# A change to a kernel

A Trainium2 kernel in raw Bass. Each change is traced through the code before it is run; then its result is given, and at the end why.

## The inputs

The reference program's inputs, by name, type and shape:

~~~text
x: float32 [16, 256, 512]
ctx_2048: float32 [16, 256, 512]
L0_attn_qkv_w: float32 [3072, 512]
L0_attn_qkv_b: float32 [3072]
L0_attn_out_w: float32 [512, 2048]
L0_attn_out_b: float32 [512]
L0_attn_sinks: float32 [32]
L0_xattn_ssm_kernel: float32 [32, 512]
L0_xattn_D: float32 [32]
L0_ffn_factors: float32 [8, 512, 512]
L0_ffn_bias: float32 [512]
~~~

## The kernel

This version passes the check below. Parts that the changes do not touch are left out, as marked.

~~~python
import math
from contextlib import ExitStack
import numpy as np
import concourse.bass as bass
from concourse import mybir
F32 = mybir.dt.float32
F32R = mybir.dt.float32r
ALU = mybir.AluOpType
ACT = mybir.ActivationFunctionType
AX = mybir.AxisListType
P = 128
B, T, D = 16, 256, 512
NT = T // P
KD = D // P
HD = 64
NKV, QM = 8, 4
NH = NKV * QM
GS = NKV // 2
GW = (QM + 2) * HD
# ... lines 20 to 22 left out
CHUNK = 2 * (QM + 2) * HD
EPS = 1e-5
SK = P + T
# ... lines 26 to 30 left out
NY = BG * NPAIR
# ... lines 32 to 50 left out
    before = np.where(k <= q, MASKED, 0.0)
# ... lines 52 to 57 left out
def attention_part(nc, x, wqkv, bqkv, wout, bout, sinks, rope, masks, ident, factors, ssm_pad, dcoef,
# ... lines 59 to 62 left out
    with ExitStack() as ctx:
        def sb(name, shape, dt=F32):
            return ctx.enter_context(nc.sbuf_tensor(name, shape, dt))
        def ps(name):
            return ctx.enter_context(nc.psum_tensor(name, [P, 512], F32))
        def sem(name):
            return ctx.enter_context(nc.semaphore(name))
        wh = sb("wh", [P, GS, KD, GW], F32R)
        wl = sb("wl", [P, GS, KD, GW], F32R)
        woh = sb("woh", [P, GS, 2, D], F32R)
        wol = sb("wol", [P, GS, 2, D], F32R)
        bias_sb = sb("bias_sb", [P, GS, GW])
        bo_sb = sb("bo_sb", [P, D])
        sink_sb = sb("sink_sb", [P, NH])
        rope_sb = sb("rope_sb", [P, NT, 2, HD])
        mask_sb = sb("mask_sb", [P, SK])
# ... lines 79 to 86 stand in the diff
        rstd = sb("rstd", [P, NT])
        mhalf = sb("mhalf", [P, NT])
        qk = sb("qk", [P, 2, QM + 1, HD])
        m1 = sb("m1", [P, 2, QM + 1, HD])
# ... lines 91 to 97 stand in the diff
        sk = sb("sk", [P, 4, 2 * NT])
        es = sb("es", [P, 4, 2 * NT])
        pT = sb("pT", [P, 2, 2, SK])
        den = sb("den", [P, 2 * NT])
        rden = sb("rden", [P, 2 * NT])
        o_sb = sb("o_sb", [P, 2, NT, QM, HD])
        oTh = sb("oTh", [P, 2, NT, 2, P], F32R)
        oTl = sb("oTl", [P, 2, NT, 2, P], F32R)
        xb = sb("xb", [P, NT, D])
        x1 = sb("x1", [P, NT, D])
        work = sb("work", [P, 3 * CHUNK])
# ... lines 109 to 112 left out
        ve2 = sb("ve2", [P, NT])
        rs2 = sb("rs2", [P, NT])
        tap0 = sb("tap0", [CH, 2])
        wP = ps("wP")
        tP = ps("tP")
        sP = [ps("sP0"), ps("sP1")]
        pP = ps("pP")
        vP = ps("vP")
        oP = [ps("oP0"), ps("oP1")]
# ... lines 122 to 126 left out
        hi_done = sem("hi_done")
# ... lines 128 to 135 left out
        x_landed = sem("x_landed")
# ... lines 137 to 140 left out
        ve_ready = sem("ve_ready")
        rstd_ready = sem("rstd_ready")
        xn_ready = sem("xn_ready")
        xt_done = sem("xt_done")
        xt_hi = sem("xt_hi")
        xt_lo = sem("xt_lo")
# ... lines 147 to 157 stand in the diff
        sk_ready = sem("sk_ready")
# ... lines 159 to 166 stand in the diff
        o_ready = sem("o_ready")
        ot_done = sem("ot_done")
        ot_hi = sem("ot_hi")
        ot_lo = sem("ot_lo")
        out_done = sem("out_done")
        xb_ready = sem("xb_ready")
        x1_ready = sem("x1_ready")
        ln2_chain = sem("ln2_chain")
        ve2_ready = sem("ve2_ready")
        rs2_ready = sem("rs2_ready")
        x1n_ready = sem("x1n_ready")
        x1t_done = sem("x1t_done")
        x1t_evac = sem("x1t_evac")
# ... lines 180 to 183 left out
        NM, HM = 2 * B // 2, B // 2
        def chunks(gs):
            return [("qkv", g, i) for g in gs for i in range(2)] + [("out", g, i) for g in gs for i in range(2)]
        first_chunks, second_chunks = chunks(range(GS)), chunks(range(GS, NKV))
        NF = len(first_chunks)
        def raw_of(c):
            kind, g, i = c
            if kind == "qkv":
                return wqkv[:, i * 2:i * 2 + 2, g, :], 2 * GW
            return wout[:, 2 * g + i, :], D
        def placed(c, w, wo):
            kind, g, i = c
# ... lines 196 to 201 stand in the diff
            eng.wait_ge(s, value)
        class Body:
            def __init__(self, m, sweep, number=None):
                self.m, self.sweep, self.number = m, sweep, number
                self.first = number == 0
                self.drain = number == NM
                self.joint = number == HM
            def here(self, p, lag):
                n = p - lag
                return not (self.first and n < 0) and not (self.drain and n >= 0)
            def old_sweep(self):
                return 0 if self.joint else self.sweep
        def bodies(eng, body):
            body(Body(0, 0, 0))
            body(Body(1, 0, 1))
            with eng.Fori(2, HM - 1) as m:
                body(Body(m, 0))
            body(Body(HM - 1, 0, HM - 1))
            body(Body(HM, 1, HM))
            body(Body(HM + 1, 1, HM + 1))
            with eng.Fori(HM + 2, NM - 1) as m:
# ... lines 223 to 228 stand in the diff
        def _(sp):
            sp.dma_start(x_in[:], rows(x, 0)).then_inc(x_landed, 16)
            sp.dma_start(id_sb[:], ident).then_inc(id_in, 16)
            def load_raw(n, c):
                src, width = raw_of(c)
                dst = work[:, (n % 3) * CHUNK:(n % 3) * CHUNK + width]
                if c[0] == "qkv":
                    dst = dst.rearrange("p (c n) -> p c n", c=2)
                sp.dma_start(dst, src).then_inc(raw_in[n % 3], 16)
            for n, c in enumerate(first_chunks):
                if n == 2:
                    sp.dma_start(bias_sb[:].rearrange("p g n -> p (g n)"), bqkv[0:GS * GW].partition_broadcast(P)).then_inc(c_in, 16)
                    sp.dma_start(rope_sb[:].rearrange("p t a d -> p t (a d)"), rope).then_inc(c_in, 16)
                if n == 4:
# ... lines 243 to 248 stand in the diff
            sp.dma_start(tap0[:, 0:1], ssm_pad[:, P - 1:P], allow_slow_non_contiguous=True).then_inc(tap_in, 16)
            sp.dma_start(tap0[:, 1:2], dcoef).then_inc(tap_in, 16)
            sp.dma_start(pad_dram, ssm_pad).then_inc(tap_in, 16)
            sp.dma_start(xb[:], rows(x, 0)).then_inc(xb_landed, 16)
            def split_loads(n):
                sp.wait_ge(lo_done, NF + n)
                load_raw(3 * (NF + n), second_chunks[n])
            def split_stores(n):
                kind, g, i = second_chunks[n]
                width = raw_of(second_chunks[n])[1]
                dst = (wq_dram if kind == "qkv" else wo_dram)[g - GS]
                sp.wait_ge(hi_done, NF + n + 1)
                sp.wait_ge(lo_done, NF + n + 1)
                for part in range(2):
                    sp.dma_start(dst[part][:, i * width:(i + 1) * width],
                                 work[:, (part + 1) * CHUNK:(part + 1) * CHUNK + width]).then_inc(spill, 16)
# ... lines 265 to 287 stand in the diff
                    sp.wait_ge(x1_ready, 4 * m - 2 + 2 * a)
                    sp.dma_start(rows(x1_dram if y.old_sweep() else part_dram, b), x1[:]).then_inc(x1_stored, 16)
                    if not (y.drain and a == 1):
                        nb = b + 1
                        late = y.old_sweep() == 1
                        if y.joint and a == 1:
                            nb, late = 0, True
                        if late:
                            sp.wait_ge(x1_stored, 16 * (2 * m - B + a))
                        sp.dma_start(xb[:], rows(part_dram if late else x, nb)).then_inc(xb_landed, 16)
                    if y.old_sweep():
                        sp.wait_ge(x1t_evac, 4 * m - 2 + 2 * a - 2 * B)
                        sp.dma_start(q2_dram[b], x1T).then_inc(x1t_stored, 16)
            bodies(sp, body)
            sp.wait_ge(x1_stored, 16 * 2 * B)
            sp.wait_ge(x1t_stored, 16 * B)
            sp.wait_ge(tap_out, 16)
# ... lines 305 to 319 stand in the diff
                last.then_inc(xt_done, 1)
            def qkv(y, p, j):
                h = 16 * y.m + 2 * p + j
# ... lines 323 to 332 stand in the diff
                wait(pe, qk_ready, h)
                wait(pe, v_ready, h)
# ... lines 335 to 358 stand in the diff
                last.then_inc(qt_done, 1)
# ... lines 360 to 381 stand in the diff
            def pv(y, u, j):
# ... lines 383 to 390 stand in the diff
                for a in range(2):
                    o = vP[:, a * P * 2:a * P * 2 + HD + 1]
                    pe.matmul(o, pT[:, s, a, 0:P], vu[:, 0, :], start=True, stop=True)
                    o = vP[:, a * P * 2 + P:a * P * 2 + P + HD + 1]
                    pe.matmul(o, pT[:, s, a, P:2 * P], vu[:, 0, :], start=True, stop=False)
                    last = pe.matmul(o, pT[:, s, a, 2 * P:3 * P], vu[:, 1, :], start=False, stop=True)
                last.then_inc(pv_done, 1)
# ... lines 398 to 408 stand in the diff
                                            o_sb[:, p % 2, t, 2 * c:2 * c + 2, :].rearrange("p a d -> p (a d)"), id_sb[:])
                last.then_inc(ot_done, 1)
# ... lines 411 to 424 stand in the diff
                    pe.wait_ge(wo_in[g], 32)
                if g == 0:
                    wait(pe, x1_ready, 4 * y.m + 2 * ((p - 5) // 4) - 1 + j)
                steps = [(oTh, woh), (oTl, woh), (oTh, wol)]
                for c in range(2):
                    for n, (a, w) in enumerate(steps):
                        last = pe.matmul(oP[j][:], a[:, (p - 5) % 2, j, c, :], w[:, g, c, :],
                                         start=(g == 0 and c == 0 and n == 0), stop=(g == GS - 1 and c == 1 and n == 2))
# ... lines 433 to 475 stand in the diff
            def split_high(n, src, dst):
                act.copy(dst, src).then_inc(hi_done, 1)
            def second_high(n):
                width = raw_of(second_chunks[n])[1]
                act.wait_ge(raw_in[0], 16 * ((NF + 2) // 3 + n + 1))
                wait(act, spill, 32 * n)
                if n == 0:
                    act.wait_ge(lo_done, NF)
                split_high(n, work[:, 0:width], work[:, CHUNK:CHUNK + width].bitcast(F32R))
            def reload(g):
                act.wait_ge(qkv_done, 16 * (HM - 1) + 2 * (4 + g) + 2)
                act.wait_ge(v_ready, 16 * (HM - 1) + 2 * (4 + g) + 2)
                act.wait_ge(spill, 32 * len(second_chunks))
                act.dma_start(wh[:, g].rearrange("p c n -> p (c n)").bitcast(F32), wq_dram[g, 0]).then_inc(w_in[g], 16)
                act.dma_start(wl[:, g].rearrange("p c n -> p (c n)").bitcast(F32), wq_dram[g, 1]).then_inc(w_in[g], 16)
                act.dma_start(bias_sb[:, g], bqkv[(GS + g) * GW:(GS + g + 1) * GW].partition_broadcast(P)).then_inc(w_in[g], 16)
            def reload_out(g):
# ... lines 493 to 508 stand in the diff
                act.wait_ge(nm_ready, h + 1)
                for a in range(2):
                    for t in range(NT):
                        cols = slice(t * P, P + 2 * t * P)
                        last = act.activation(pr[:, s, a, cols], pr[:, s, a, cols], ACT.Exp,
                                              bias=nm[:, s, 2 * a + t:2 * a + t + 1], scale=SM_SCALE)
                    last.then_inc(exp_done, 1)
# ... lines 516 to 526 stand in the diff
                wait(act, out_done, 2 * u - 2)
                act.copy(oTh[:, p % 2].rearrange("p t c n -> p (t c n)"), tP[:, 0:512]).then_inc(ot_hi, 1)
            def x1_evac(y, p, j):
                n = 4 * y.m - 4 + 2 * (p // 4) - 2 * B + j
# ... lines 531 to 559 stand in the diff
                        reload(3)
                    if y.joint and 2 <= p < 6:
                        reload_out(p - 2)
            bodies(act, body)
        @block.gpsimd
        def _(pool):
            pool.memset(mhalf[:], -0.5).then_inc(mhalf_set, 1)
            pool.memset(vv[:, :, :, HD:HD + 1], 1.0).then_inc(ones_set, 1)
            pool.wait_ge(mhalf_set, 1)
# ... lines 569 to 596 stand in the diff
                            last = pool.tensor_tensor(xb[:, t, :], xb[:, t, :], bo_sb[:], ALU.add)
                        last.then_inc(xb_ready, 1)
                    if y.first:
                        if p > 0:
                            pool.wait_ge(f_in, 16 * p)
                            pool.dma_start(fsum[:], factors[p], accum_op=ALU.add, max_dma_last_dim=4 * D).then_inc(f_in, 16)
                        else:
                            pool.dma_start(fsum[:], factors[0]).then_inc(f_in, 16)
                    if y.first and p == 7:
# ... lines 606 to 610 left out
        def _(dve):
            def layernorm_start(src, st, mvv, ve, chain, n, ready):
                for t in range(NT):
                    last = dve.bn_stats(st[:, t, :], src[:, t, :])
                last.then_inc(chain, 1)
                wait_apart(dve, passed, (chain, n + 1))
                for t in range(NT):
                    last = dve.bn_aggr(mvv[:, t, :], st[:, t, :])
                last.then_inc(chain, 1)
                dve.wait_ge(chain, n + 2)
                dve.tensor_scalar(ve[:], mvv[:, :, 1], EPS, None, ALU.add).then_inc(ready, 1)
            def layernorm_end(dst, src, mvv, rs, done):
                for t in range(NT):
                    dve.tensor_scalar(dst[:, t, :], src[:, t, :], mvv[:, t, 0:1], rs[:, t:t + 1],
                                      ALU.subtract, ALU.mult).then_inc(done, 1)
            def ln1_start(v):
                dve.wait_ge(x_landed, 16 * v + 16)
                layernorm_start(x_in, stats, mv, veps, ln_chain, 2 * v, ve_ready)
            def ln1_end(v):
# ... lines 630 to 641 stand in the diff
                wait(dve, out_done, 2 * u - 2)
                dve.tensor_tensor(oTl[:, p % 2].rearrange("p t c n -> p (t c n)"), tP[:, 0:512],
                                  oTh[:, p % 2].rearrange("p t c n -> p (t c n)").bitcast(F32), ALU.subtract).then_inc(ot_lo, 1)
            def qkv_evac(y, p, j):
# ... lines 646 to 677 stand in the diff
                wait_apart(dve, passed, (mask_landed, 16), (s_done, h + 1), (pt_done, 2 * (h - 3)), (es_ready, h - 3))
                for a in range(2):
                    for t in range(NT):
                        cols = slice(t * P, P + 2 * t * P)
                        last = dve.tensor_tensor_reduce(pr[:, s, a, cols], sP[a][:, cols], mask_sb[:, cols], 1.0, -3.0e38,
                                                        ALU.add, ALU.max, mx[:, s, 2 * a + t:2 * a + t + 1])
                last.then_inc(masked, 1)
                dve.wait_ge(masked, h + 1)
                dve.tensor_scalar(nm[:, s, :], mx[:, s, :], -SM_SCALE, None, ALU.mult).then_inc(nm_ready, 1)
# ... lines 687 to 691 left out
            def normalise(y, u, j):
# ... lines 693 to 697 left out
                dve.tensor_tensor(den[:].unsqueeze(2), v4[:, :, HD:HD + 1], es[:, s, :].unsqueeze(2), ALU.add).then_inc(den_ready, 1)
# ... lines 699 to 702 left out
                    wait(dve, ot_done, 8 * y.m + u - 1)
                dve.tensor_tensor(o_sb[:, u % 2, :, 2 * j:2 * j + 2, :].rearrange("p t a d -> p a t d"),
# ... lines 705 to 722 stand in the diff
                v = 2 * y.m - 2 + a - B
                dve.wait_ge(rs2_ready, v + 1)
                wait(dve, x1t_done, 2 * v)
                layernorm_end(x1n, x1, mv2, rs2, x1n_ready)
# ... lines 727 to 739 stand in the diff
                width = raw_of(second_chunks[n])[1]
                dve.wait_ge(hi_done, NF + n + 1)
                dve.tensor_tensor(work[:, 2 * CHUNK:2 * CHUNK + width].bitcast(F32R), work[:, 0:width],
                                  work[:, CHUNK:CHUNK + width], ALU.subtract).then_inc(lo_done, 1)
# ... lines 744 to 778 stand in the diff
        def sb(name, shape):
            return ctx.enter_context(nc.sbuf_tensor(name, shape, F32))
        def sem(name):
            return ctx.enter_context(nc.semaphore(name))
        kk = sb("kk", [P, 2, KD, 12, BG])
        tap = sb("tap", [P, 2, D])
        kv = sb("kv", [P, 2, KD, NY])
        qs = sb("qs", [P, 2, KD, 12, BG])
# ... lines 787 to 809 left out
        def wait(eng, s, value):
            if isinstance(value, int) and value <= 0:
                return
            eng.wait_ge(s, value)
# ... lines 814 to 825 left out
        def _(pool):
            def body(u, h, bg, s):
# ... lines 828 to 830 left out
                k0 = kk[:, s, :, 0:8, :].rearrange("p c i b -> p c (i b)")
# ... lines 832 to 866 left out
        def _(pe):
            def body(u, h, bg, s):
# ... lines 869 to 871 left out
                for d in range(KD):
                    for c in range(d, KD):
                        last = pe.matmul(y[:, s, c, 0:NY], tap[:, s, d * P:(d + 1) * P], kv[:, s, c - d, :],
# ... lines 875 to 904 left out
def mix_part(nc, x1_dram, big, bias, ident, fsum, out):
    NV = B * NT
    with ExitStack() as ctx:
        def sb(name, shape):
            return ctx.enter_context(nc.sbuf_tensor(name, shape, F32))
        def sem(name):
            return ctx.enter_context(nc.semaphore(name))
# ... lines 912 to 946 left out
        def wait(eng, s, value):
            if isinstance(value, int) and value <= 0:
                return
            eng.wait_ge(s, value)
# ... lines 951 to 975 left out
        def _(act):
# ... lines 977 to 983 left out
            rows = out.rearrange("b (t p) d -> (b t) p d", p=P)
# ... lines 985 to 1007 left out
        def _(pe):
            pe.wait_ge(const_in, 32)
            def body(v, w):
                t, m = w % 2, w // 2
                if has(v, 0):
                    pe.wait_ge(staged[m], 4 * (v - w) + 16)
                    wait(pe, x2_ready, v - 1)
                    for c in range(KD):
                        last = pe.transpose(aP[t][:, c * P:(c + 1) * P], stage[:, m, c, t * P:(t + 1) * P], id3[:])
# ... lines 1017 to 1057 left out
def decoder_layer(nc, x, ctxt, wqkv, bqkv, wout, bout, sinks, ssm_pad, dcoef, factors, bias, rope, masks, ident, out):
# ... lines 1059 to 1061 left out
    with nc.sbuf_tensor("fsum", [P, KD, D], F32) as fsum:
# ... lines 1063 to 1104 left out
~~~

## The check

Each version is built for the chip and then run in the instruction-level simulator with its race detector on. The run must end, and the outputs must be finite and agree with the reference within bounds. A version can fail by a data race, a semaphore race, a deadlock, NaN or inf, wrong values, a read of memory that it has not written, or a refusal by the build. The simulator fills memory that was never written with NaN and refuses most reads of bytes that still belong to an earlier tile.

## Change 1, to the kernel above

~~~diff
--- before.py
+++ after.py
@@ -79,8 +79,8 @@
         id_sb = sb("id_sb", [P, P])
         x_in = sb("x_in", [P, NT, D])
         xn = sb("xn", [P, NT, D])
-        xTh = sb("xTh", [P, NT, KD, P], F32R)
-        xTl = sb("xTl", [P, NT, KD, P], F32R)
+        xTh = sb("xTh", [P, 2, NT, KD, P], F32R)
+        xTl = sb("xTl", [P, 2, NT, KD, P], F32R)
         stats = sb("stats", [P, NT, 6])
         mv = sb("mv", [P, NT, 2])
         veps = sb("veps", [P, NT])
@@ -91,7 +91,8 @@
         m2 = sb("m2", [P, 2, QM + 1, HD])
         qr = sb("qr", [P, 2, QM + 2, HD])
         vv = sb("vv", [P, NKV, NT, HD + 1])
-        qT = sb("qT", [P, 2, 3, T])
+        qTh = sb("qTh", [P, 2, 3, T], F32R)
+        qTl = sb("qTl", [P, 2, 3, T], F32R)
         pr = sb("pr", [P, 4, 2, SK])
         mx = sb("mx", [P, 4, 2 * NT])
         nm = sb("nm", [P, 4, 2 * NT])
@@ -147,11 +148,11 @@
         qkv_done = sem("qkv_done")
         qk_ready = sem("qk_ready")
         v_ready = sem("v_ready")
-        m1_ready = sem("m1_ready")
-        m2_ready = sem("m2_ready")
+        m_ready = sem("m_ready")
         qr_ready = sem("qr_ready")
         qt_done = sem("qt_done")
-        qt_evac = sem("qt_evac")
+        qt_hi = sem("qt_hi")
+        qt_lo = sem("qt_lo")
         s_done = sem("s_done")
         masked = sem("masked")
         nm_ready = sem("nm_ready")
@@ -159,8 +160,7 @@
         exp_done = sem("exp_done")
         es_ready = sem("es_ready")
         pt_done = sem("pt_done")
-        pt_evac0 = sem("pt_evac0")
-        pt_evac1 = sem("pt_evac1")
+        pt_evac = sem("pt_evac")
         pv_done = sem("pv_done")
         den_ready = sem("den_ready")
         rden_ready = sem("rden_ready")
@@ -196,6 +196,13 @@
             if kind == "qkv":
                 return w[:, g % GS, i * 2:i * 2 + 2, :].rearrange("p c n -> p (c n)")
             return wo[:, g % GS, i, :]
+        FIRST_PEELED = 4
+        def first_of(k):
+            return range(min(FIRST_PEELED + 2 * k, NF), min(FIRST_PEELED + 2 * k + 2, NF))
+        def second_step(n):
+            return divmod((NF - FIRST_PEELED) // 2 + n, 16)
+        def second_of(number, k):
+            return [n for n in range(len(second_chunks)) if second_step(n) == (number, k)]
         def wait(eng, s, value):
             if isinstance(value, int) and value <= 0:
                 return
@@ -223,6 +230,8 @@
                 body(Body(m, 1))
             body(Body(NM - 1, 1, NM - 1))
             body(Body(NM, 1, NM))
+        def x_next(y, p, j):
+            return p % 4 in (1, 2) and j == 0 and not (y.drain or y.number == NM - 1 and p >= 4)
         def rows(a, b):
             return a[b].rearrange("(t p) d -> p t d", p=P)
         @block.sync
@@ -243,6 +252,9 @@
                     sp.dma_start(mask_sb[:], masks).then_inc(mask_landed, 16)
                     sp.dma_start(sink_sb[:], sinks.partition_broadcast(P)).then_inc(c_in, 16)
                     sp.dma_start(bo_sb[:], bout.partition_broadcast(P)).then_inc(c_in, 16)
+                if n == 6:
+                    sp.wait_ge(xn_ready, 2)
+                    sp.dma_start(x_in[:], rows(x, 1)).then_inc(x_landed, 16)
                 if n >= 3:
                     sp.wait_ge(lo_done, n - 2)
                 load_raw(n, c)
@@ -265,23 +277,25 @@
             def body(y):
                 m = y.m
                 if y.first:
-                    sp.wait_ge(xn_ready, 2)
-                    sp.dma_start(x_in[:], rows(x, 1)).then_inc(x_landed, 16)
-                    for n in range(len(second_chunks)):
+                    sp.wait_ge(xn_ready, 4)
+                    sp.dma_start(x_in[:], rows(x, 2)).then_inc(x_landed, 16)
+                for n in range(len(second_chunks)):
+                    if y.number == second_step(n)[0]:
                         split_loads(n)
                         split_stores(n)
-                        if n == 9:
-                            sp.wait_ge(xn_ready, 4)
-                            sp.dma_start(x_in[:], rows(x, 2)).then_inc(x_landed, 16)
+                if y.first:
+                    sp.wait_ge(xn_ready, 6)
+                    sp.dma_start(x_in[:], rows(x, 3)).then_inc(x_landed, 16)
+                    return
+                if y.number == 1:
                     sp.wait_ge(tap_added, 1)
                     sp.wait_ge(tap_in, 48)
                     sp.dma_start(pad_dram[:, P - 1:P], tap0[:, 0:1], allow_slow_non_contiguous=True).then_inc(tap_out, 16)
-                    return
                 for a in range(2):
                     b = 2 * m + a + 1 - B * y.sweep
                     if y.number == HM - 1 and a == 1:
                         b = 0
-                    if not (y.drain or y.number == NM - 1 and a == 1):
+                    if not (y.drain or y.number == NM - 1 and a == 1 or y.number == 1 and a == 0):
                         sp.wait_ge(xn_ready, 4 * m + 2 * a + 2)
                         sp.dma_start(x_in[:], rows(x, b)).then_inc(x_landed, 16)
                     b = 2 * m - 2 + a - B * y.old_sweep()
@@ -305,15 +319,37 @@
         @block.tensor
         def _(pe):
             pe.wait_ge(id_in, 16)
-            def x_transposes(y, p, j):
-                v = 2 * y.m + p // 4
-                wait(pe, qt_evac, 16 * y.m + 2 * p - 2 + j)
-                if j == 0:
-                    wait(pe, ot_hi, 8 * y.m + p - 4)
-                    wait(pe, ot_lo, 8 * y.m + p - 4)
-                if y.first and p == 0 and j == 1:
-                    pe.wait_ge(xt_hi, 1)
-                    pe.wait_ge(xt_lo, 1)
+            def tp_free(y, p, j, slot):
+                w = 2 * y.m + p // 4
+                r = p % 4
+                last = slot == "last"
+                q_uses = 16 * NM if y.drain and p > 0 else 16 * y.m + 2 * (p - 1) + j + last
+                o_uses = 8 * NM if y.drain and p >= 4 else 8 * y.m + p - 4
+                x_uses = 2 * (w + 1) + [0, not (j == 0), 1 + (j == 1), 2][r]
+                if r == 1 and j == 0 or r == 2 and j == 0:
+                    x_uses = 2 * (w + 1) + r - 1
+                if y.number in (NM - 1, NM):
+                    x_uses = 4 * B if y.drain or p >= 4 else x_uses
+                x1_uses = 2 * (w - 2 - B) + (0 if r < 3 or j == 0 else 1 if slot == "first" else 2)
+                if y.first or y.drain or y.joint or y.number == NM - 1:
+                    wait(pe, qt_lo, q_uses)
+                    wait(pe, ot_lo, o_uses)
+                    wait(pe, xt_lo, x_uses)
+                    if y.old_sweep():
+                        wait(pe, x1t_evac, x1_uses)
+                elif slot == "last":
+                    pe.wait_ge(qt_lo, q_uses)
+                elif slot == "first":
+                    pe.wait_ge(x1t_evac, x1_uses)
+                elif j == 0:
+                    pe.wait_ge(ot_lo, o_uses)
+                elif r in (1, 2):
+                    pe.wait_ge(xt_lo, x_uses)
+                elif r == 3 and y.old_sweep():
+                    pe.wait_ge(x1t_evac, x1_uses)
+                else:
+                    pe.wait_ge(qt_lo, q_uses)
+            def x_transposes(v, j):
                 pe.wait_ge(xn_ready, 2 * v + j + 1)
                 for c in range(KD):
                     last = pe.transpose(tP[:, c * P:(c + 1) * P], xn[:, j, c * P:(c + 1) * P], id_sb[:])
@@ -323,10 +359,8 @@
                 v = 2 * y.m + p // 4
                 g = p % GS
                 if p % 4 == 0:
-                    pe.wait_ge(xt_hi, 2 * v + j + 1)
                     pe.wait_ge(xt_lo, 2 * v + j + 1)
                 if y.first and p < GS:
-                    pe.wait_ge(hi_done, 2 * p + 2)
                     pe.wait_ge(lo_done, 2 * p + 2)
                 if y.joint and p < GS:
                     pe.wait_ge(w_in[p], 48)
@@ -335,24 +369,13 @@
                 steps = [(xTh, wh), (xTl, wh), (xTh, wl)]
                 for c in range(KD):
                     for n, (a, w) in enumerate(steps):
-                        last = pe.matmul(wP[:, 0:GW], a[:, j, c, :], w[:, g, c, :],
+                        last = pe.matmul(wP[:, 0:GW], a[:, p // 4, j, c, :], w[:, g, c, :],
                                          start=(c == 0 and n == 0), stop=(c == KD - 1 and n == 2))
                 last.then_inc(qkv_done, 1)
             def q_transposes(y, p, j):
                 h = 16 * y.m + 2 * (p - 1) + j
                 pe.wait_ge(qr_ready, h + 1)
-                wait(pe, qt_evac, h)
-                if p % 4 == 0 and not y.drain:
-                    pe.wait_ge(xt_hi, 4 * y.m + p // 2 + j + 1)
-                    pe.wait_ge(xt_lo, 4 * y.m + p // 2 + j + 1)
-                if j == 0:
-                    wait(pe, ot_hi, 8 * y.m + p - 4)
-                    wait(pe, ot_lo, 8 * y.m + p - 4)
-                if y.old_sweep():
-                    if p % 4 == 3 and j == 0:
-                        pe.wait_ge(x1t_evac, 4 * y.m - 2 * B - 2 + 2 * (p // 4))
-                    if p % 4 == 2 and j == 1:
-                        pe.wait_ge(x1t_evac, 4 * y.m - 2 * B - 3 + 2 * (p // 4))
+                tp_free(y, p, j, "middle")
                 for c in range(3):
                     last = pe.transpose(tP[:, c * P:(c + 1) * P],
                                         qr[:, j, 2 * c:2 * c + 2, :].rearrange("p a d -> p (a d)"), id_sb[:])
@@ -360,22 +383,20 @@
             def scores(y, p, j):
                 h = 16 * y.m + 2 * (p - 2) + j
                 s = p % 2
-                pe.wait_ge(qt_evac, h - j + 2)
+                pe.wait_ge(qt_lo, h - j + 2)
                 wait(pe, masked, h)
                 for t in range(NT):
                     for a in range(2):
                         r = slice(a * HD, a * HD + HD)
                         k0 = t * P
-                        last = pe.matmul(sP[a][:, k0:P + 2 * k0], qT[r, s, j, t * P:(t + 1) * P],
-                                         qT[r, s, 2, 0:(t + 1) * P], start=True, stop=True)
+                        for n, (q, k) in enumerate([(qTh, qTh), (qTl, qTh), (qTh, qTl)]):
+                            last = pe.matmul(sP[a][:, k0:P + 2 * k0], q[r, s, j, t * P:(t + 1) * P],
+                                             k[r, s, 2, 0:(t + 1) * P], start=(n == 0), stop=(n == 2))
                 last.then_inc(s_done, 1)
             def p_transposes(y, p, j, a):
                 h = 16 * y.m + 2 * (p - 3) + j
                 pe.wait_ge(exp_done, 2 * h + a + 1)
-                if a == 0:
-                    wait(pe, pt_evac1, h)
-                else:
-                    pe.wait_ge(pt_evac0, h + 1)
+                wait(pe, pt_evac, 2 * h + a)
                 for c in range(3):
                     last = pe.transpose(pP[:, c * P:(c + 1) * P], pr[:, (2 * p + 2 + j) % 4, a, c * P:(c + 1) * P], id_sb[:])
                 last.then_inc(pt_done, 1)
@@ -383,8 +404,7 @@
                 h = 16 * y.m + 2 * u + j
                 s = j % 2
                 vu = vv[:, u % NKV]
-                pe.wait_ge(pt_evac0, h + 1)
-                pe.wait_ge(pt_evac1, h + 1)
+                pe.wait_ge(pt_evac, 2 * h + 2)
                 pe.wait_ge(v_ready, h - j + 2)
                 pe.wait_ge(ones_set, 1)
                 wait(pe, o_ready, h)
@@ -398,11 +418,7 @@
             def o_transposes(y, p):
                 u = 8 * y.m + p - 4
                 pe.wait_ge(o_ready, 2 * u + 2)
-                pe.wait_ge(qt_evac, 16 * NM if y.drain else 2 * u + 8)
-                wait(pe, ot_hi, u)
-                wait(pe, ot_lo, u)
-                if y.drain and p == 3:
-                    pe.wait_ge(x1t_evac, 4 * y.m - 2 * B - 2)
+                tp_free(y, p, 1, "last")
                 for t in range(NT):
                     for c in range(2):
                         last = pe.transpose(tP[:, (2 * t + c) * P:(2 * t + c + 1) * P],
@@ -411,14 +427,11 @@
             def out_projection(y, p, j):
                 u = 8 * y.m + p - 5
                 g = (p - 5) % GS
-                pe.wait_ge(ot_hi, u + 1)
                 pe.wait_ge(ot_lo, u + 1)
                 if y.first:
                     pe.wait_ge(lo_done, 2 * GS + 2 * (p - 5) + 2)
-                    pe.wait_ge(hi_done, 2 * GS + 2 * (p - 5) + 2)
                 if y.number == 1 and p == 0:
                     pe.wait_ge(lo_done, NF)
-                    pe.wait_ge(hi_done, NF)
                 if y.joint and p >= 5:
                     pe.wait_ge(wo_in[g], 32)
                 if y.number == HM + 1 and p == 0:
@@ -433,43 +446,40 @@
                 last.then_inc(out_done, 1)
             def x1_transposes(y, p, j):
                 pe.wait_ge(x1n_ready, 4 * y.m - 4 + 2 * (p // 4) - 2 * B + j + 1)
-                u = 8 * NM if y.drain and p >= 4 else 8 * y.m + p - 4 + j
-                if not y.drain:
-                    pe.wait_ge(qt_evac, 16 * y.m + 2 * p - 1 + j)
-                pe.wait_ge(ot_hi, u)
-                pe.wait_ge(ot_lo, u)
-                if j == 1:
-                    pe.wait_ge(x1t_evac, 4 * y.m - 4 + 2 * (p // 4) - 2 * B + 1)
+                tp_free(y, p, j, "first" if j else "last")
                 for c in range(KD):
                     last = pe.transpose(tP[:, c * P:(c + 1) * P], x1n[:, j, c * P:(c + 1) * P], id_sb[:])
                 last.then_inc(x1t_done, 1)
+            x_transposes(0, 0)
+            pe.wait_ge(xt_lo, 1)
+            x_transposes(0, 1)
             def body(y):
                 for p in range(8):
                     for j in range(2):
-                        fresh = p % 4 == 0 and not y.drain
-                        if fresh:
-                            x_transposes(y, p, j)
                         if y.here(p, 3):
                             p_transposes(y, p, j, 0)
-                        if not fresh and not y.drain:
+                        if not y.drain:
                             qkv(y, p, j)
+                        if p % 4 == 3 and j == 1 and y.old_sweep():
+                            x1_transposes(y, p, j)
                         if y.here(p, 3):
                             p_transposes(y, p, j, 1)
                         if y.here(p, 1):
                             q_transposes(y, p, j)
                         if y.here(p, 2):
                             scores(y, p, j)
+                        if x_next(y, p, j):
+                            tp_free(y, p, j, "last")
+                            x_transposes(2 * y.m + p // 4 + 1, p % 4 - 1)
+                        if p % 4 == 3 and j == 0 and y.old_sweep():
+                            x1_transposes(y, p, j)
+                        if j == 1 and y.here(p, 4):
+                            o_transposes(y, p)
                         u, jj = (p - 4, 1) if j == 0 else (p - 3, 0)
                         if y.here(u, 0):
                             pv(y, u, jj)
-                        if fresh:
-                            qkv(y, p, j)
-                        if j == 1 and y.here(p, 4):
-                            o_transposes(y, p)
                         if y.here(p, 5):
                             out_projection(y, p, j)
-                        if p % 4 == 2 and y.old_sweep():
-                            x1_transposes(y, p, j)
             bodies(pe, body)
         @block.scalar
         def _(act):
@@ -493,16 +503,16 @@
                 act.wait_ge(out_done, 16 * (HM - 1) + 2 * (4 + g) + 2)
                 act.dma_start(woh[:, g].rearrange("p c n -> p (c n)").bitcast(F32), wo_dram[g, 0]).then_inc(wo_in[g], 16)
                 act.dma_start(wol[:, g].rearrange("p c n -> p (c n)").bitcast(F32), wo_dram[g, 1]).then_inc(wo_in[g], 16)
-            def x_high(y, p, j):
-                act.wait_ge(xt_done, 4 * y.m + p // 2 + j + 1)
-                wait(act, qkv_done, 16 * y.m + 2 * p - 1 + j)
-                act.copy(xTh[:, j], tP[:, 0:D].rearrange("p (c t) -> p c t", c=KD)).then_inc(xt_hi, 1)
+            def x_high(v, s, j):
+                act.wait_ge(xt_done, 2 * v + j + 1)
+                wait(act, qkv_done, 8 * v - 8)
+                act.copy(xTh[:, s, j], tP[:, 0:D].rearrange("p (c t) -> p c t", c=KD)).then_inc(xt_hi, 1)
             def q_evac(y, p, j):
                 h = 16 * y.m + 2 * (p - 1) + j
                 act.wait_ge(qt_done, h + 1)
                 wait(act, s_done, h - j - 2)
-                act.copy(qT[:, (p - 1) % 2, :, j * P:(j + 1) * P],
-                         tP[:, 0:3 * P].rearrange("p (c t) -> p c t", c=3)).then_inc(qt_evac, 1)
+                act.copy(qTh[:, (p - 1) % 2, :, j * P:(j + 1) * P],
+                         tP[:, 0:3 * P].rearrange("p (c t) -> p c t", c=3)).then_inc(qt_hi, 1)
             def exps(y, p, j):
                 h = 16 * y.m + 2 * (p - 2) + j
                 s = (2 * p + j) % 4
@@ -516,11 +526,12 @@
                 act.wait_ge(sk_ready, h + 1)
                 wait(act, den_ready, h - 3)
                 act.activation(es[:, s, :], sk[:, s, :], ACT.Exp).then_inc(es_ready, 1)
-            def p_evac(y, p, j):
+            def p_evac(y, p, j, a):
                 h = 16 * y.m + 2 * (p - 3) + j
-                act.wait_ge(pt_done, 2 * h + 1)
-                wait(act, pv_done, h - 1)
-                act.copy(pT[:, j, 0, :], pP[:, 0:SK]).then_inc(pt_evac0, 1)
+                act.wait_ge(pt_done, 2 * h + a + 1)
+                if a == 0:
+                    wait(act, pv_done, h - 1)
+                act.copy(pT[:, j, a, :], pP[:, 0:SK]).then_inc(pt_evac, 1)
             def o_high(y, p):
                 u = 8 * y.m + p - 4
                 act.wait_ge(ot_done, u + 1)
@@ -531,29 +542,38 @@
                 act.wait_ge(x1t_done, n + 1)
                 wait(act, x1t_stored, 8 * (n - j))
                 act.copy(x1T[:, :, j * P:(j + 1) * P], tP[:, 0:D].rearrange("p (c t) -> p c t", c=KD)).then_inc(x1t_evac, 1)
-            for n, c in enumerate(first_chunks):
+            def first_high(n):
+                width = raw_of(first_chunks[n])[1]
                 act.wait_ge(raw_in[n % 3], 16 * (n // 3 + 1))
-                width = raw_of(c)[1]
-                split_high(n, work[:, (n % 3) * CHUNK:(n % 3) * CHUNK + width], placed(c, wh, woh))
-                if n == 1:
-                    x_high(Body(0, 0, 0), 0, 0)
+                split_high(n, work[:, (n % 3) * CHUNK:(n % 3) * CHUNK + width], placed(first_chunks[n], wh, woh))
+            for n in range(FIRST_PEELED):
+                first_high(n)
+                if n < NT:
+                    x_high(0, 0, n)
             def body(y):
                 for p in range(8):
                     for j in range(2):
-                        if p % 4 == 0 and not y.drain and not (y.first and p == 0 and j == 0):
-                            x_high(y, p, j)
                         if y.here(p, 3):
-                            p_evac(y, p, j)
+                            p_evac(y, p, j, 0)
+                        if p % 4 == 3 and j == 1 and y.old_sweep():
+                            x1_evac(y, p, j)
+                        if y.here(p, 3):
+                            p_evac(y, p, j, 1)
                         if y.here(p, 1):
                             q_evac(y, p, j)
+                        if x_next(y, p, j):
+                            x_high(2 * y.m + p // 4 + 1, (p // 4 + 1) % 2, p % 4 - 1)
+                        if p % 4 == 3 and j == 0 and y.old_sweep():
+                            x1_evac(y, p, j)
+                        if j == 1 and y.here(p, 4):
+                            o_high(y, p)
                         if y.here(p, 2):
                             exps(y, p, j)
-                        if j == 1 and y.here(p, 4):
-                            o_high(y, p)
-                        if p % 4 == 2 and y.old_sweep():
-                            x1_evac(y, p, j)
                         if y.first:
-                            second_high(2 * p + j)
+                            for n in first_of(2 * p + j):
+                                first_high(n)
+                        for n in second_of(y.number, 2 * p + j):
+                            second_high(n)
                     if y.number == HM - 1 and p >= 5:
                         reload(p - 5)
                     if y.joint and p == 0:
@@ -569,28 +589,29 @@
             def power(src, dst, ready, done, n):
                 pool.wait_ge(ready, n)
                 pool.tensor_tensor(dst[:], src[:], mhalf[:], ALU.pow).then_inc(done, 1)
-            def sin_part(y, p, j):
+            def cos_sin_parts(y, p, j):
                 h = 16 * y.m + 2 * p + j
                 pool.wait_ge(qk_ready, h + 1)
                 wait(pool, qr_ready, h - 1)
+                pool.tensor_tensor(m1[:, j], qk[:, j], rope_sb[:, j, 0:1, :].broadcast_to([P, QM + 1, HD]), ALU.mult)
                 half = HD // 2
                 for s in range(2):
                     d, o = s * half, (1 - s) * half
                     last = pool.tensor_tensor(m2[:, j, :, d:d + half], qk[:, j, :, o:o + half],
                                               rope_sb[:, j, 1:2, d:d + half].broadcast_to([P, QM + 1, half]), ALU.mult)
-                last.then_inc(m2_ready, 1)
+                last.then_inc(m_ready, 1)
             power(veps, rstd, ve_ready, rstd_ready, 1)
             pool.wait_ge(c_in, 16 * NCONST)
             def body(y):
                 for p in range(8):
                     for j in range(2):
                         if not y.drain:
-                            sin_part(y, p, j)
+                            cos_sin_parts(y, p, j)
+                        if p % 4 == 0 and j == 0 and not (y.drain or y.number == NM - 1 and p == 4):
+                            power(veps, rstd, ve_ready, rstd_ready, 2 * y.m + p // 4 + 2)
+                        if p % 4 == 1 and j == 0 and y.old_sweep():
+                            power(ve2, rs2, ve2_ready, rs2_ready, 2 * y.m - 1 + p // 4 - B)
                     a = p // 4
-                    if p % 4 == 0 and y.old_sweep() and not y.first:
-                        power(ve2, rs2, ve2_ready, rs2_ready, 2 * y.m - 1 + a - B)
-                    if p % 4 == 2 and not (y.drain or y.number == NM - 1 and p == 6):
-                        power(veps, rstd, ve_ready, rstd_ready, 2 * y.m + a + 2)
                     if p % 4 == 3 and not y.old_sweep() and not (y.first and a == 0) and not (y.joint and a == 1):
                         pool.wait_ge(xb_landed, 16 * (2 * y.m + a))
                         for t in range(NT):
@@ -630,12 +651,17 @@
                 dve.wait_ge(rstd_ready, v + 1)
                 wait(dve, xt_done, 2 * v)
                 layernorm_end(xn, x_in, mv, rstd, xn_ready)
-            def x_low(y, p, j):
-                n = 4 * y.m + p // 2 + j
-                dve.wait_ge(xt_hi, n + 1)
-                wait(dve, qkv_done, 16 * y.m + 2 * p - 1 + j)
-                dve.tensor_tensor(xTl[:, j].rearrange("p c t -> p (c t)"), tP[:, 0:D],
-                                  xTh[:, j].rearrange("p c t -> p (c t)").bitcast(F32), ALU.subtract).then_inc(xt_lo, 1)
+            def x_low(v, s, j):
+                dve.wait_ge(xt_hi, 2 * v + j + 1)
+                wait(dve, qkv_done, 8 * v - 8)
+                dve.tensor_tensor(xTl[:, s, j].rearrange("p c t -> p (c t)"), tP[:, 0:D],
+                                  xTh[:, s, j].rearrange("p c t -> p (c t)").bitcast(F32), ALU.subtract).then_inc(xt_lo, 1)
+            def q_low(y, p, j):
+                h = 16 * y.m + 2 * (p - 1) + j
+                dve.wait_ge(qt_hi, h + 1)
+                wait(dve, s_done, h - j - 2)
+                dve.tensor_tensor(qTl[:, (p - 1) % 2, :, j * P:(j + 1) * P], tP[:, 0:3 * P].rearrange("p (c t) -> p c t", c=3),
+                                  qTh[:, (p - 1) % 2, :, j * P:(j + 1) * P].bitcast(F32), ALU.subtract).then_inc(qt_lo, 1)
             def o_low(y, p):
                 u = 8 * y.m + p - 4
                 dve.wait_ge(ot_hi, u + 1)
@@ -646,32 +672,20 @@
                 h = 16 * y.m + 2 * p + j
                 g = p % GS
                 dve.wait_ge(qkv_done, h + 1)
-                wait(dve, m2_ready, h - 1)
+                wait(dve, m_ready, h - 1)
                 if y.joint and p < GS:
                     dve.wait_ge(w_in[g], 48)
                 dve.tensor_tensor(qk[:, j].rearrange("p a d -> p (a d)"), wP[:, 0:RW], bias_sb[:, g, 0:RW],
                                   ALU.add).then_inc(qk_ready, 1)
                 wait(dve, pv_done, h - j - 14)
                 dve.tensor_tensor(vv[:, p, j, 0:HD], wP[:, RW:GW], bias_sb[:, g, RW:GW], ALU.add).then_inc(v_ready, 1)
-            def cos_part(y, p, j):
-                h = 16 * y.m + 2 * p + j
-                dve.wait_ge(qk_ready, h + 1)
-                wait(dve, qr_ready, h - 1)
-                dve.tensor_tensor(m1[:, j], qk[:, j], rope_sb[:, j, 0:1, :].broadcast_to([P, QM + 1, HD]),
-                                  ALU.mult).then_inc(m1_ready, 1)
             def rotate(y, u, j):
                 h = 16 * y.m + 2 * u + j
-                dve.wait_ge(m1_ready, h + 1)
-                dve.wait_ge(m2_ready, h + 1)
+                dve.wait_ge(m_ready, h + 1)
                 wait(dve, qt_done, h - 1)
                 dve.tensor_tensor(qr[:, j, 0:QM], m1[:, j, 0:QM], m2[:, j, 0:QM], ALU.add)
                 dve.tensor_tensor(qr[:, j, QM:QM + 2], m1[:, j, QM:QM + 1].broadcast_to([P, 2, HD]),
                                   m2[:, j, QM:QM + 1].broadcast_to([P, 2, HD]), ALU.add).then_inc(qr_ready, 1)
-            def p_evac(y, p, j):
-                h = 16 * y.m + 2 * (p - 3) + j
-                dve.wait_ge(pt_done, 2 * h + 2)
-                wait(dve, pv_done, h - 1)
-                dve.tensor_copy(pT[:, j, 1, :], pP[:, 0:SK]).then_inc(pt_evac1, 1)
             def mask_max(y, p, j):
                 h = 16 * y.m + 2 * (p - 2) + j
                 s = (2 * p + j) % 4
@@ -705,18 +719,17 @@
                                   vP[:].rearrange("p (a t n) -> p a t n", a=2, t=2)[:, :, :, 0:HD],
                                   rden[:].rearrange("p (a t) -> p a t", a=2).unsqueeze(3).broadcast_to([P, 2, NT, HD]),
                                   ALU.mult).then_inc(o_ready, 1)
-            def residual(y, a):
+            def residual(y, a, t):
                 v = 2 * y.m - 2 + a
                 late = y.old_sweep()
                 if late:
                     dve.wait_ge(xb_landed, 16 * v + 16)
                 else:
                     dve.wait_ge(xb_ready, v + 1)
-                dve.wait_ge(out_done, 8 * v + 8)
+                dve.wait_ge(out_done, 8 * v + 7 + t)
                 wait(dve, x1_stored, 16 * v)
-                for t in range(NT):
-                    dve.tensor_tensor(x1[:, t, :], oP[t][:], xb[:, t, :], ALU.add).then_inc(x1_ready, 1)
-                if late:
+                dve.tensor_tensor(x1[:, t, :], oP[t][:], xb[:, t, :], ALU.add).then_inc(x1_ready, 1)
+                if late and t == NT - 1:
                     dve.wait_ge(x1_ready, 2 * v + 2)
                     layernorm_start(x1, st2, mv2, ve2, ln2_chain, 2 * (v - B), ve2_ready)
             def ln2_end(y, a):
@@ -727,13 +740,16 @@
             dve.wait_ge(mhalf_set, 1)
             ln1_start(0)
             ln1_end(0)
-            for n, c in enumerate(first_chunks):
+            def first_low(n):
+                c = first_chunks[n]
                 width = raw_of(c)[1]
                 dve.wait_ge(hi_done, n + 1)
                 dve.tensor_tensor(placed(c, wl, wol), work[:, (n % 3) * CHUNK:(n % 3) * CHUNK + width],
                                   placed(c, wh, woh).bitcast(F32), ALU.subtract).then_inc(lo_done, 1)
-                if n == 1:
-                    x_low(Body(0, 0, 0), 0, 0)
+            for n in range(FIRST_PEELED):
+                first_low(n)
+                if n < NT:
+                    x_low(0, 0, n)
             dve.wait_ge(c_in, 16 * NCONST)
             dve.wait_ge(ones_set, 1)
             def second_low(n):
@@ -744,35 +760,37 @@
             def body(y):
                 for p in range(8):
                     for j in range(2):
-                        if p % 4 == 0 and not y.drain and not (y.first and p == 0 and j == 0):
-                            x_low(y, p, j)
                         u, jj = (p - 1, 1) if j == 0 else (p, 0)
                         if y.here(u, 0):
                             rotate(y, u, jj)
-                        if y.here(p, 3):
-                            p_evac(y, p, j)
                         if not y.drain:
                             qkv_evac(y, p, j)
-                            cos_part(y, p, j)
+                        if y.here(p, 1):
+                            q_low(y, p, j)
                         if y.here(p, 2):
                             mask_max(y, p, j)
+                        if x_next(y, p, j):
+                            x_low(2 * y.m + p // 4 + 1, (p // 4 + 1) % 2, p % 4 - 1)
+                        if j == 1 and y.here(p, 4):
+                            o_low(y, p)
                         u, jj = (p - 4, 1) if j == 0 else (p - 3, 0)
                         if y.here(u, 0):
                             normalise(y, u, jj)
-                        if j == 1 and y.here(p, 4):
-                            o_low(y, p)
-                        if p % 4 == 1 and not y.first:
-                            if j == 0:
-                                residual(y, p // 4)
-                            elif y.old_sweep():
-                                ln2_end(y, p // 4)
-                        if p % 4 == 2 and not (y.drain or y.number == NM - 1 and p == 6):
+                        if p % 4 == 0 and not (y.drain or y.number == NM - 1 and p == 4):
                             if j == 0:
                                 ln1_start(2 * y.m + p // 4 + 1)
                             else:
                                 ln1_end(2 * y.m + p // 4 + 1)
+                        if not y.first:
+                            if p % 4 == j ^ 1 and p % 4 < 2:
+                                residual(y, p // 4, 1 - j)
+                            if p % 4 == 1 and j == 1 and y.old_sweep():
+                                ln2_end(y, p // 4)
                         if y.first:
-                            second_low(2 * p + j)
+                            for n in first_of(2 * p + j):
+                                first_low(n)
+                        for n in second_of(y.number, 2 * p + j):
+                            second_low(n)
             bodies(dve, body)
 def conv_part(nc, ctx_in, pad_dram, q2_dram, big):
     with ExitStack() as ctx:
~~~

### Trace

1. Hunks in order.
- `xTh`/`xTl` gain a 2-slot axis. `qT` becomes F32R `qTh`/`qTl`.
- Semaphores: `m_ready` replaces `m1_ready`/`m2_ready`, `qt_hi`/`qt_lo` replace `qt_evac`, and `pt_evac` replaces the pair.
- `FIRST_PEELED`, `first_of`, `second_step`, `second_of` and `x_next` are new.
- SP: x batches 1, 2, 3 are loaded at new places. Second chunks spread over bodies 0 and 1. The tap write moves to body 1.
- PE: `tp_free` guards `tP`. Transposes are reordered, scores take three matmuls, and the `hi_done`, `xt_hi`, `ot_hi` waits go.
- ACT: both `p_evac` halves, x one batch ahead, first chunks inside body 0.
- Pool: the cosine product joins the sine; the powers move.
- DVE: `q_low` added, `cos_part` and `p_evac` removed, `residual` split by t, layer norms moved.

2. Space. In bytes per partition: wh+wl 49152, woh+wol 32768, bias 6144, bo 2048, sink 128, rope 1024, mask 1536, id 512, x_in+xn 8192, xTh+xTl 16384, qk+m1+m2 7680, qr 3072, vv 4160, qTh+qTl 12288, pr 12288, pT 6144, o_sb 4096, oTh+oTl 8192, xb+x1 8192, work 9216, fsum 8192. That is 201408. The small ones add about 450. The left-out lines 109 to 112 hold `x1n` and `x1T`, which are views of `work` and already counted, plus `st2` and `mv2`. The total is near 201900. The Trainium skill's SBUF page gives about 208 KiB usable, so roughly 11 KB remains. It fits, with the hidden shapes inferred.

3. New operands. `qTh` is written by ACT and `qTl` by DVE from one PSUM input and one SBUF input, which is legal. `scores` opens with `start=(n == 0)` and closes with `stop=(n == 2)`. The a=0 and a=1 groups sit in separate banks sP0 and sP1, and t=0 closes before t=1 starts, so no `first_mm` clears an open group. hi·hi, lo·hi and hi·lo are the same terms the projections use.

4. Does the order of `tP` uses agree on three engines? PE at j=0: q, then x (p%4 = 1, 2) or x1 half 0 (p%4 = 3). At j=1: x1 half 1, q, o. ACT: `x1_evac` at j=1 between the `p_evac`s, `q_evac`, `x_high`, `x1_evac` at j=0, `o_high`. DVE: `q_low`, `x_low`, `o_low`. The orders agree.

5. `tp_free`, steady trip m=2, p=5, w=5.
- q(5,0) follows o at p=4, u=16: `ot_lo` ≥ 17, the count after it.
- x(v=6, half 0): `qt_lo` ≥ 32+8+0+1 = 41; q(5,0) has h=40.
- q(5,1): `xt_lo` ≥ 12+1 = 13, which is v=6 half 0.
- o at p=5: `qt_lo` ≥ 42, which is q(5,1).
- p=6, j=1: 14, which is half 1.
- At p=7 without an old second sweep, q(7,1) takes `qt_lo` ≥ 45, from q(7,0).

Each wait names the immediately preceding use. The DVE low part waits for the ACT high part, so the ACT read is ordered too.

6. Second sweep, body 9, p=3, w=18: x1 half 0 waits for q(3,0). Half 1 takes `x1t_evac` ≥ 1, and q(3,1) takes 2. All match n=0, 1.

7. Special bodies, where an excessive count would hang.
- Body 0: x at p=1 asks `qt_lo` 1 and `xt_lo` 2; x at p=2 asks `xt_lo` 3. Both are already due.
- Body 15: p≥4 asks `xt_lo` 64, and 32 batches give 64. p=3 j=1 asks `x1t_evac` 25, then 26, from a base of 24.
- Drain: q runs only at p=0, with 254 and 255; o there asks 256. At p=3, x1 half 1 asks 29 and o asks 30, and half 1 stands before o. At p=7, 31 is asked with base 30.

No count exceeds what precedes it.

8. x slots. `x_high` writes slot (p//4+1)%2 for v=2m+p//4+1, the parity `qkv` reads as `p // 4`. The wait `qkv_done` 8v-8 covers all four groups of v-2. For v=2 that is 8, and x(2) comes at p=5 of body 0, after p=0..3. `qkv` at p%4==0 waits `xt_lo` 2v+j+1.

9. qT slots: u=p-1 written in slot (p-1)%2 waits `s_done` h-j-2, the completed scores of u-2. `scores` at p reads slot p%2 for u=p-2 after `qt_lo` ≥ h-j+2, both halves. This closes.

10. pP and pT. PE's transposes a=0 and a=1 wait `pt_evac` 2h and 2h+1; `pv` waits 2h+2. ACT waits `pv_done` h-1 before a=0, and a=1 follows on its FIFO queue. PE's a=1 transpose needs ACT's first half, which precedes the second half. No cycle.

11. Prologue and chunks. NF is 16. Chunks 0..3 are peeled and 4..15 fall at steps 0..5. `qkv` asks lo 2p+2: p=2 asks 6, produced at step 0; p=3 asks 8, step 1. Output projection at p=5 asks 10, and at p=7 14, long met. SP's load n asks lo n-2, three behind. Second n=0 falls at step 6, with raw_in[0] = 112 from six first loads plus one. n=9 is at step 15; n=10..15 are steps 0..5 of body 1. SP uses the same `second_step`. Dropping `hi_done` is covered since each low waits its high.

12. Can SP starve a layer norm? x(1) loads at n==6, before that load's lo wait. x(2) loads after the prologue, whose last lo wait is 13 (step 4), before `ln1_start(2)` at p=4. x(3) loads after second chunk 9, DVE's last step of body 0; `ln1_start(3)` is in body 1. Body 1 skips a=0, and a=1 loads b=4 after `xn_ready` 8. In the late sweep, a=1 stands behind `x1t_evac` from p=3, while DVE asks at p=4; PE's x1 at p=3 needs only earlier DVE work. No cycle.

13. Pool. `m1` has no increment of its own, but `m_ready` is on the last of the three Pool instructions. Does that show `m1` landed? The GPSIMD page says a core starts N+1 only after its share of N, and that completion needs all eight cores, so the last completion covers `m1`. `qr_ready` h-1 guards m1/m2 and `m_ready` h-1 guards qk. The powers follow the matching `ve_ready` increments: ln1 in DVE slot (0,0), ln2 in (1,0). Both are issued there without needing later Pool work.

14. `residual`: `p % 4 == j ^ 1` parses as p%4 == (j^1), giving (0,1) with t=0 and (1,0) with t=1. `out_done` 8v+7+t is the last group's half t. PE's g==0 matmul at p=1 waits `x1_ready` 4m-3+j, the same half. The ln2 start waits 2v+2. The `ln2_end` wait `x1t_done` 2v is satisfied by x1 at the previous p%4=3.

15. Forecast. No fault was found. The riskiest access is the PE rewrite of `tP` under a single wait; `elif r in (1, 2): pe.wait_ge(xt_lo, x_uses)` and its siblings close it by naming the preceding use exactly. The remaining doubt is the hidden `wait_apart`. A pass is expected.

Verdict before the run: it passes the check (chance of passing: 80 in 100).

### Result

The version passed the check.

## Why change 1 passed

A near version deadlocked:

~~~text
DeadlockException: Deadlock detected!
simulate(): machine quiescent with 16 timeline(s) still parked — deadlock:
  Core 0: SP waits for DVE, DVE waits for SP.
  The program has branches, so an instruction said to be still to come may never run.
  Core 0: SP is stuck at I-160 (DMACopy, kernel.py:275): lo_done (Sem108) is 26 and must be >= 27. DVE I-13857 (TensorTensor, kernel.py:756) would add 1, but comes 6 instructions after I-13848, where DVE is stuck; 5 more instructions would add to it.
[cut]
~~~

From that version to this one:

~~~diff
--- before.py
+++ after.py
@@ -285,4 +285,6 @@
                         split_stores(n)
                 if y.first:
+                    sp.wait_ge(xn_ready, 6)
+                    sp.dma_start(x_in[:], rows(x, 3)).then_inc(x_landed, 16)
                     return
                 if y.number == 1:
@@ -294,5 +296,5 @@
                     if y.number == HM - 1 and a == 1:
                         b = 0
-                    if not (y.drain or y.number == NM - 1 and a == 1):
+                    if not (y.drain or y.number == NM - 1 and a == 1 or y.number == 1 and a == 0):
                         sp.wait_ge(xn_ready, 4 * m + 2 * a + 2)
                         sp.dma_start(x_in[:], rows(x, b)).then_inc(x_landed, 16)
~~~

Most easily broken was the order of SP's queue against DVE at the turn into body 1. DVE's first step there reaches `ln1_start(2 * y.m + p // 4 + 1)`, which is `ln1_start(3)`, before `second_low(10)`. It waits for `x_landed` ≥ 64, so x batch 3 must be requested without the result of `second_low(10)`. This version requests it at the end of body 0: `sp.wait_ge(xn_ready, 6)`, then `rows(x, 3)`. That wait needs only `ln1_end(2)` in body 0, and body 1 skips its a=0 load.

In the near version batch 3 came from that a=0 load, which stands after the loop of `split_loads` and `split_stores` in SP's body 1. Chunk 10's stores wait for `lo_done` ≥ NF + 10 + 1 = 27. The message shows 26, exactly 16 first lows plus second chunks 0 to 9, with the missing add six instructions past the point where DVE is stuck. The five further adds are chunks 11 to 15. DVE's wait is not named; it is likely `x_landed` in `ln1_start(3)`. The deciding rule comes from the code: each engine's stream meets its waits in order, so a load behind a wait cannot feed work that must precede that wait's increment.

The trace in hindsight. The forecast was right. Step 12 decided it: "x(3) loads after second chunk 9, DVE's last step of body 0; `ln1_start(3)` is in body 1" is the dependency that the near version lacked, and "Body 1 skips a=0" is its other half. Step 11 gives the chunk schedule behind it: n=9 at step 15 of body 0, n=10 at step 0 of body 1. Step 2 rested on left-out shapes for `st2` and `mv2`; its printed sum recounts to 201408. Step 15 left `wait_apart` open. The pass settles the space doubt for the build and, in the simulator, the order doubts; no run on a chip is shown.

To carry over. When work is spread over loop bodies, put each engine's waits in program order around the body boundary, and check that every load is issued ahead of any wait on work that its consumer performs only after using that load.
